# Layer-0 feature fetch: wider one-hot matmul share per group, with the vector engine's pick step paced against the indirect gathers

A Trainium2 kernel in raw Bass, reviewed for correctness before it was run.

## The reference

~~~python
import numpy as np
import jax
import jax.numpy as jnp
def _softmax(x, axis=-1):
    return jax.nn.softmax(x, axis=axis)
def _gelu(x):
    return jax.nn.gelu(x, approximate=True)
def _silu(x):
    return jax.nn.silu(x)
def _sigmoid(x):
    return jax.nn.sigmoid(x)
def _layernorm(x, axis=-1, eps=1e-05):
    m = jnp.mean(x, axis=axis, keepdims=True)
    v = jnp.var(x, axis=axis, keepdims=True)
    return (x - m) / jnp.sqrt(v + eps)
def _scatter_add(tgt, idx, src, axis=0):
    return tgt.at[idx].add(src)
def _segment_sum(src, seg, n):
    return jax.ops.segment_sum(src, seg, n)
kernel_name = 'mk_gnn_preln_d2_gnn_r8_deb663'
def setup_inputs(seed: int=0):
    np.random.seed(seed)
    _w = jnp.asarray
    def _rec_inputs():
        import jax
        import jax.numpy as jnp
        _gk = jax.random.key(seed)
        x = -0.0005121 + 1.001 * jax.random.normal(jax.random.fold_in(_gk, 1), (12500, 32), jnp.float32)
        _s = jax.random.randint(jax.random.fold_in(_gk, 2), (200000,), 0, 12500, jnp.int32)
        _d = jax.random.randint(jax.random.fold_in(_gk, 3), (200000,), 0, 12500, jnp.int32)
        _loop = jnp.arange(12500, dtype=jnp.int32)
        src = jnp.concatenate([_s, _d, _loop])
        dst = jnp.concatenate([_d, _s, _loop])
        _o = jnp.argsort(dst, stable=True)
        src = src[_o]
        dst = dst[_o]
        edge_type_86 = jax.random.randint(jax.random.fold_in(_gk, 12), (412500,), 0, 86, jnp.int32)
        return (x, src, dst, edge_type_86)
    x, src, dst, edge_type_86 = _rec_inputs()
    def _L0_gnn_setup():
        import jax, jax.numpy as jnp
        import numpy as np
        N_NODES = 12500
        N_EDGES = 200000
        DIM1 = 32
        LEAKY_SLOPE = 0.01
        key = jax.random.key(seed)
        k1, k2, k3, k4 = jax.random.split(key, 4)
        h = jax.random.normal(k1, (N_NODES, DIM1), dtype=jnp.float32)
        attn_w = jax.random.normal(k2, (2 * DIM1,), dtype=jnp.float32) * (1.0 / np.sqrt(2 * DIM1))
        src = jax.random.randint(k3, (N_EDGES,), 0, N_NODES, dtype=jnp.int32)
        dst = jax.random.randint(k4, (N_EDGES,), 0, N_NODES, dtype=jnp.int32)
        return {'h': h, 'attn_w': attn_w, 'src': src, 'dst': dst}
    _L0_gnn_all = _L0_gnn_setup()
    _L0_gnn_in = {k: v for k, v in _L0_gnn_all.items() if k in ('attn_w',)}
    del _L0_gnn_all
    def _L1_gnn_setup():
        import jax, jax.numpy as jnp
        import numpy as np
        N_NODES = 6250
        N_EDGES = 100000
        INP_DIM = 32
        OUT_DIM = 32
        ATTN_DIM = 32
        NUM_RELS = 86
        NUM_BASES = 16
        GAMMA = 0.0
        key = jax.random.key(seed)
        ks = jax.random.split(key, 12)
        return {'h': jax.random.normal(ks[0], (N_NODES, INP_DIM), jnp.float32), 'weight': jax.random.normal(ks[1], (NUM_BASES, INP_DIM, OUT_DIM), jnp.float32), 'w_comp': jax.random.normal(ks[2], (NUM_RELS, NUM_BASES), jnp.float32), 'self_loop_weight': jax.random.normal(ks[3], (INP_DIM, OUT_DIM), jnp.float32), 'A1_w': jax.random.normal(ks[4], (ATTN_DIM, INP_DIM), jnp.float32), 'A1_b': jax.random.normal(ks[5], (ATTN_DIM,), jnp.float32), 'A2_w': jax.random.normal(ks[6], (ATTN_DIM, INP_DIM), jnp.float32), 'A2_b': jax.random.normal(ks[7], (ATTN_DIM,), jnp.float32), 'rel_emb': jax.random.normal(ks[8], (NUM_RELS, ATTN_DIM), jnp.float32), 'src': jax.random.randint(ks[9], (N_EDGES,), 0, N_NODES, jnp.int32), 'dst': jax.random.randint(ks[10], (N_EDGES,), 0, N_NODES, jnp.int32), 'etype': jax.random.randint(ks[11], (N_EDGES,), 0, NUM_RELS, jnp.int32)}
    _L1_gnn_all = _L1_gnn_setup()
    _L1_gnn_in = {k: v for k, v in _L1_gnn_all.items() if k in ('weight', 'w_comp', 'self_loop_weight', 'A1_w', 'A1_b', 'A2_w', 'A2_b', 'rel_emb')}
    del _L1_gnn_all
    return {'x': x, 'src': src, 'dst': dst, 'edge_type_86': edge_type_86, 'L0_gnn_attn_w': _L0_gnn_in['attn_w'], 'L1_gnn_weight': _L1_gnn_in['weight'], 'L1_gnn_w_comp': _L1_gnn_in['w_comp'], 'L1_gnn_self_loop_weight': _L1_gnn_in['self_loop_weight'], 'L1_gnn_A1_w': _L1_gnn_in['A1_w'], 'L1_gnn_A1_b': _L1_gnn_in['A1_b'], 'L1_gnn_A2_w': _L1_gnn_in['A2_w'], 'L1_gnn_A2_b': _L1_gnn_in['A2_b'], 'L1_gnn_rel_emb': _L1_gnn_in['rel_emb']}
def reference(x, src, dst, edge_type_86, L0_gnn_attn_w, L1_gnn_weight, L1_gnn_w_comp, L1_gnn_self_loop_weight, L1_gnn_A1_w, L1_gnn_A1_b, L1_gnn_A2_w, L1_gnn_A2_b, L1_gnn_rel_emb):
    import jax
    import jax.numpy as jnp
    def _L0_gnn_ref(h, attn_w, src, dst):
        import jax, jax.numpy as jnp
        import numpy as np
        N_NODES = 12500
        N_EDGES = 200000
        DIM1 = 32
        LEAKY_SLOPE = 0.01
        N, d = h.shape
        s_src = h @ attn_w[:d]
        s_dst = h @ attn_w[d:]
        e = s_src[src] + s_dst[dst]
        e = jnp.where(e >= 0, e, LEAKY_SLOPE * e)
        m = jax.ops.segment_max(e, dst, num_segments=N)
        ex = jnp.exp(e - m[dst])
        denom = jax.ops.segment_sum(ex, dst, num_segments=N)
        alpha = ex / denom[dst]
        out = jax.ops.segment_sum(h[src] * alpha[:, None], dst, num_segments=N)
        return out
    def _L1_gnn_ref(h, weight, w_comp, self_loop_weight, A1_w, A1_b, A2_w, A2_b, rel_emb, src, dst, etype):
        import jax, jax.numpy as jnp
        import numpy as np
        N_NODES = 6250
        N_EDGES = 100000
        INP_DIM = 32
        OUT_DIM = 32
        ATTN_DIM = 32
        NUM_RELS = 86
        NUM_BASES = 16
        GAMMA = 0.0
        E = src.shape[0]
        N = h.shape[0]
        x = h[src]
        y = h[dst]
        c = w_comp[etype]
        xb = jnp.einsum('ei,bio->ebo', x, weight)
        msg = jnp.einsum('eb,ebo->eo', c, xb)
        x_hat = x @ A1_w.T + A1_b
        y_hat = y @ A2_w.T + A2_b + rel_emb[etype]
        scale = jnp.sqrt(jnp.asarray(INP_DIM, h.dtype))
        a = jnp.tanh(jax.nn.relu(jnp.sum(x_hat * y_hat, axis=-1) / scale))
        a = jnp.where(a > GAMMA, a, jnp.zeros_like(a))
        nei = jax.ops.segment_sum(a[:, None] * msg, dst, num_segments=N)
        last_e = jax.ops.segment_max(jnp.arange(E, dtype=jnp.int32), dst, num_segments=N)
        last_e = jnp.clip(last_e, 0, E - 1)
        curr = h[src[last_e]] @ self_loop_weight
        in_deg = jax.ops.segment_sum(jnp.ones((E,), h.dtype), dst, num_segments=N)
        h_new = jnp.where((in_deg > 0)[:, None], nei + curr, jnp.zeros_like(nei))
        return jax.nn.relu(h_new)
    h = jnp.maximum(_layernorm(x, axis=-1), 0.0)
    x = x + _L0_gnn_ref(h, L0_gnn_attn_w, src, dst)
    h = jnp.maximum(_layernorm(x, axis=-1), 0.0)
    x = x + _L1_gnn_ref(h, L1_gnn_weight, L1_gnn_w_comp, L1_gnn_self_loop_weight, L1_gnn_A1_w, L1_gnn_A1_b, L1_gnn_A2_w, L1_gnn_A2_b, L1_gnn_rel_emb, src, dst, edge_type_86)
    return x
_drawn_inputs = setup_inputs
def setup_inputs(seed=0):
    import zlib
    import numpy as np
    out = dict(_drawn_inputs(seed))
    spreads = {}
    factors = {}
    for name, (base, spread) in spreads.items():
        noise = np.random.default_rng([zlib.crc32(name.encode()), seed]).standard_normal(out[name].shape)
        drawn = base * np.exp(spread * noise) if base else spread * noise
        out[name] = jnp.asarray(drawn.astype(out[name].dtype))
    for name, factor in factors.items():
        out[name] = (out[name] * factor).astype(out[name].dtype)
    return out
~~~

## The kernel before

This version passed the check below.

Parts that the change does not touch are left out, as marked.

~~~python
from contextlib import ExitStack
import concourse.bass as bass
from concourse import mybir
fp32 = mybir.dt.float32
bf16 = mybir.dt.bfloat16
u32 = mybir.dt.uint32
ALU = mybir.AluOpType
ACT = mybir.ActivationFunctionType
AX = mybir.AxisListType
P = 128
N, D, E = 12500, 32, 412500
RELS, BASES = 86, 16
J = 98
NP = P * J
K = 62
GROUPS = 52
T = K * GROUPS
EP = P * T
EB = 512
NEB = EP // EB
SB = 14
SH = SB // 2
K1 = 24
GROUPS1 = T // K1
PAIRS1 = GROUPS1 // 2
KT = T - GROUPS1 * K1
NB = 4
QUADS = GROUPS // NB
F0 = D + 2
W0 = D + 2
R8 = 16
RP = -(-RELS // R8)
SLOTS = RP * R8
X1 = R8
M1 = X1 + 2 * D
W1 = M1 + R8 * D
STORED = (RP - 1) * W1 + M1 + (RELS - (RP - 1) * R8) * D
CN = 3 * D + SLOTS
CHUNKS = 7
TB = 3
JQ = J // CHUNKS
WC = RELS * D + CN
PB = 512 // D
BIG = 1.0e38
FAR = 4.0e6
SLOPE = 0.01
EPS = 1e-5
FROM, PC = 4, 4
PG = GROUPS - FROM
KP = K - PC
NA = 112
PARTS_A = NP // NA
QA, IA = 8, 14
FT = D + 1
A1, A2, A3 = PARTS_A, PARTS_A + 7, PARTS_A + 11
TOPS = PARTS_A + 15
OHB = 3
FLOOR = 2.0 ** 100
PB0 = -(-PC // OHB)
HB = -(-PC // PB0)
CHUNKS0 = PC * QA
assert PARTS_A * NA == NP and QA * IA == NA and NA == 7 * 16 and TOPS < P and FT * IA <= 512
assert 2 * (GROUPS - NB + 1) == J and PB == R8 and GROUPS1 % 2 == 0 and 0 < KT < K1
assert E <= EP and T * (P - 1) < E and N <= NP and EP % EB == 0 and J % SB == 0
class Order:
    def __init__(self, engine, sem):
        self.engine, self.sem, self.count = engine, sem, 0
    def done(self, ins):
        ins.then_inc(self.sem, 1)
        self.count += 1
        self.engine.wait_ge(self.sem, self.count)
def build(nc, x, src, dst, etype, attn_w, weight, w_comp, self_w, a1_w, a1_b, a2_w, a2_b, rel_emb, out):
    def dram(name, shape, dt=fp32):
        return nc.dram_tensor(name, shape, dt, kind="Internal").ap()
    src_d = dram("src_padded", (EP, 1), u32)
    row_d = dram("row_of_edge", (EP, 1), u32)
    rel_d = dram("relation_in_row", (EP, 1), u32)
    dst_d = dram("dst_float", (EP, 1))
    last_d = dram("last_dst_of_block", (NEB,))
    end_d = dram("end_of_partition", (1 + P,))
    feat0_d = dram("layer0_rows", (NP, F0))
    sdst_d = dram("dst_scores", (NP, 1))
    z0_d = dram("dst_score_at_starts", (EP, 1))
    r0_d = dram("layer0_scans", (EP, W0))
    table_d = dram("layer1_rows", (NP * RP, W1))
    yhat_d = dram("y_hat", (NP, D))
    z1_d = dram("y_hat_at_starts", (EP, D))
    r1_d = dram("layer1_scans", (EP, 2 * D))
    with ExitStack() as ctx:
        def sb(name, shape, dt=fp32):
            return ctx.enter_context(nc.sbuf_tensor(name, shape, dt))
        def sem(name):
            return ctx.enter_context(nc.semaphore(name))
        cont = sb("same_dst_as_before", [P, T])
        xt = sb("x_nodes", [P, J, D])
        h = sb("h_nodes", [P, J, D])
        agg = sb("aggregate_nodes", [P, J, W0])
        yhat = agg[:, :, :].rearrange("p j c -> p (j c)")[:, 0:J * D].rearrange("p (j c) -> p j c", c=D)
        shared = sb("weights_and_zeros", [P, WC + 3 * WC // 2 + K * D // 2])
        wall = shared[0:D + 1, 0:WC]
        wlow, wa, wb = (shared[:, WC + i * WC // 2:WC + (i + 1) * WC // 2].bitcast(bf16) for i in range(3))
        wlow = wlow[0:D + 1, :]
        zeros = shared[:, WC + 3 * WC // 2:WC + 3 * WC // 2 + K * D // 2]
        wbias = sb("bias_parts", [3, CN], bf16)
        ones3 = sb("ones", [3, P], bf16)
        identb = sb("identity_b", [P, P], bf16)
        basis = shared[0:BASES, WC + WC // 2:WC + WC // 2 + D * D]
        comp_t = sb("w_comp_t", [BASES, RELS])
        rel_t = sb("rel_emb_t", [D, RELS])
        a1b = sb("a1_and_bias", [D, D + 1])
        wattn = sb("attention_weights", [P, 2 * D])
        ident = sb("identity", [P, P])
        nid_u = sb("node_id_u", [P, J], u32)
        nid = sb("node_id", [P, J])
        kcnt = sb("block_of_node", [P, J])
        kblk = sb("block_index", [P, J], u32)
        ccnt = sb("count_in_block", [P, J])
        end = sb("end", [P, J])
        start = sb("start", [P, J])
        nonempty = sb("nonempty", [P, J])
        small = sb("small", [P, J])
        rstd = sb("rstd", [P, J])
        scat = sb("start_index", [P, J], u32)
        last = sb("last_edge_index", [P, J], u32)
        idx = sb("edge_row_index", [P, NB, K], u32)
        one = sb("chunk_scalars", [P, 16])
        first_u = sb("first_dst_index", [P, 1], u32)
        cedge_u = sb("first_segment_end_index", [P, 1], u32)
        cbase_u = sb("chunk_base_u", [P, 1], u32)
        prev, cnt, full, thr, cbase, cedge, y0init, mnew, mcar, e1, e2, cneg = (one[:, i:i + 1] for i in range(12))
        ylast = sb("last_y_hat", [P, D])
        row_of_part_u = sb("row_of_part_u", [P, NA], u32)
        part_u = sb("partition_u", [P, 1], u32)
        pcol = sb("partition_scalars", [P, 12])
        rel_u = sb("slot_u", [P, R8], u32)
        slots = sb("slot", [P, R8])
        rel = sb("relation_of_edge", [P, 2, K1], u32)
        crow = sb("carry_row", [P, 2 * D])
        cin = sb("carry_in", [P, 3, D + 1])
        cfix = sb("carry_fixed", [P, 2 * D])
        cnb = sb("carry_back", [P, 2, D + 1])
        LOW = 25800
        AW = LOW + T
        arena = sb("arena", [P, AW])
        sdst_e = arena[:, LOW:AW]
        def view(at, shape, dt=None):
            n = 1
            for s in shape:
                n *= s
            assert at + n <= AW
            v = arena[:, at:at + n]
            if dt is not None:
                v = v.bitcast(dt)
                shape = shape[:-1] + [shape[-1] * (2 if dt == bf16 else 1)]
            if len(shape) == 2:
                v = v.rearrange("p (a b) -> p a b", b=shape[1])
            if len(shape) == 3:
                v = v.rearrange("p (a b c) -> p a b c", b=shape[1], c=shape[2])
            return v
        place_at = [0]
        def take(shape, dt=None):
            v = view(place_at[0], shape, dt)
            n = 1
            for size in shape:
                n *= size
            place_at[0] += n
            return v
        srci, eti, dsti, dstf = (view(i * T, [T], dt) for i, dt in enumerate((u32, u32, u32, None)))
        samples = view(4 * T, [NEB])
        junk = sdst_e[:, 0:T]
        blocks = view(0, [SB, EB])
        le = view(SB * EB, [SH, EB])
        par = view(4 * T + NEB, [T], u32)
        sq0 = sdst_e[:, 0:J * D].rearrange("p (j c) -> p j c", c=D)
        rowi = eti
        z0 = view(0, [T])
        place_at[0] = 0
        g0_from_top = view(LOW - NB * K * F0, [NB, K, F0])
        g0 = [g0_from_top[:, NB - 1 - b, :, :] for b in range(NB)]
        feat0 = agg[:, :, :].rearrange("p j c -> p (j c)")[:, 0:J * F0].rearrange("p (j c) -> p j c", c=F0)
        r0 = take([K, W0])
        r0t = take([D + 1, K + 1])
        x0x = take([D, K + 1])
        e0 = take([K])
        el0 = take([K])
        neg0 = take([K])
        tm0 = take([K])
        d0 = take([2 * K])
# ... lines 189 to 194 left out
        split = [part.rearrange("p q (f i) -> p q f i", i=IA) for part in split]
        hot_e = take([PC, P // 2], bf16)
        hot = take([PC, P // 2], bf16)
        keys = [take([PG, PC // 2], bf16) for _ in range(4)]
        spare0 = h[:, :, :].rearrange("p j c -> p (j c)")
        half_a = NA // 2
        half_rows = [take([half_a, F0]), spare0[:, 0:half_a * F0].rearrange("p (a c) -> p a c", c=F0)]
        assert place_at[0] <= LOW - NB * K * F0
        best = spare0[:, 0:PC * QA * FT].rearrange("p (k q f) -> p k q f", q=QA, f=FT)
        src_p, m_p, t_p = (sdst_e[:, i * PG * PC:(i + 1) * PG * PC].rearrange("p (g k) -> p g k", k=PC).bitcast(u32)
                           for i in range(3))
        tops = sdst_e[:, 3 * PG * PC:3 * PG * PC + 4 * NA].rearrange("p (a n) -> p a n", n=NA)
        tb = view(0, [TB, RP, W1])
        place_at[0] = TB * RP * W1
# ... lines 209 to 226 left out
        ps = ctx.enter_context(nc.psum_tensor("ps", [P, 8, 512], fp32))
# ... lines 228 to 287 left out
        s_idx_first = sem("s_idx_first")
        s_idx0 = [sem(f"s_idx0_{i}") for i in range(NB)]
        s_g0 = [sem(f"s_g0_{i}") for i in range(NB)]
        s_g0_free = sem("s_g0_free")
        s_d0 = sem("s_d0")
# ... lines 293 to 305 left out
        s_r0 = sem("s_r0")
        s_r0_d = [sem(f"s_r0_d{i}") for i in range(NB)]
        s_r0_free = sem("s_r0_free")
        s_cin = sem("s_cin")
# ... lines 310 to 356 left out
        STEP = 2 * TB
        ready = [0] + list(range(TB + 1, J - 1, STEP)) + [J]
        PARTS = len(ready) - 1
# ... lines 360 to 362 left out
        AHEAD = 2 * JQ
        ZEROED = 16 * (GROUPS + J // 2)
        INDEX, START = 10, 10
# ... lines 366 to 381 left out
        def _(sp):
# ... lines 383 to 446 left out
            sp.wait_ge(s_src_d, 16)
            sp.dma_start(src_p, src_c[:, FROM * K:T].rearrange("p (g k) -> p g k", k=K)[:, :, KP:K]) \
                .then_inc(s_cols_in, 16)
            sp.wait_ge(s_index_d, 32)
# ... lines 451 to 480 left out
            for it in range(0, QUADS - 1):
                for b in range(NB):
                    store0(b, NB * it + b, it + 1)
                    clear_unused(NB * it + b)
                    sp.dma_start(idx[:, b, :], src_c[:, bass.ds((NB * it + b + NB) * K, K)]).then_inc(s_idx0[b], 16)
            for b in range(NB):
                store0(b, GROUPS - NB + b, QUADS)
                if b == 0:
                    clear_unused(GROUPS - NB)
            for b in range(2):
                sp.wait_ge(s_g0[b], 16 * (K + KP * (QUADS - 1)))
                sp.dma_start(idx[:, b, 0:K1], row_c[:, b * K1:(b + 1) * K1]).then_inc(s_idx1[b], 16)
            def store_table(b, n):
# ... lines 494 to 563 left out
        def _(pool):
# ... lines 565 to 577 left out
            def first0(b, lo=0, hi=K):
                pool.wait_ge(s_idx_first, 1)
                for k in range(lo, hi):
                    gather(g0[b][:, k, :], feat0_d, idx[:, b, k:k + 1], s_g0[b])
            first0(0)
            first0(1)
# ... lines 584 to 607 left out
            for it in range(1, QUADS):
                for b in range(NB):
                    pool.wait_ge(s_idx0[b], 16 * it)
                    pool.wait_ge(s_g0_free, NB * it + b - 1)
                    pool.nop(nofuse=True)
                    for k in range(KP):
                        gather(g0[b][:, k, :], feat0_d, idx[:, b, k:k + 1], s_g0[b])
            def fix(rows, width, all_stored, groups, turn):
                pool.wait_ge(all_stored, groups + 1)
# ... lines 617 to 656 left out
        def _(act):
# ... lines 658 to 695 left out
            def take_turned(n):
                for i in range(HB):
                    at = slice(PB0 * i, min(PB0 * i + PB0, PC))
                    act.wait_ge(s_turned, HB * n + i + 1)
                    act.activation(hot[0:TOPS, at, :], turned[i][0:TOPS, 0:at.stop - at.start, :], ACT.Copy) \
                        .then_inc(s_hot, 1)
            for g in range(GROUPS):
                if FROM <= g + 1 < GROUPS:
                    take_turned(g + 1 - FROM)
                soft0(g, g % NB, g < GROUPS - 1)
            act.wait_ge(s_cd, 1)
            act.activation(cd[0:D + 1, :], cd[0:D + 1, :], ACT.Exp).then_inc(s_cx, 1)
# ... lines 708 to 775 left out
        def _(pe):
# ... lines 777 to 788 left out
            for n in range(PG):
                pe.wait_ge(s_hot_e, n + 1)
                for k in range(PC):
                    ins = nc.tensor.matmul(turned[k // PB0][0:TOPS, k % PB0, :], hot_e[:, k, 0:TOPS], identb[:, :],
                                           start=True, stop=True)
                    if k % PB0 == PB0 - 1 or k == PC - 1:
                        ins.then_inc(s_turned, 1)
                pe.wait_ge(s_hot, HB * (n + 1))
                for k in range(PC):
                    for q in range(QA):
                        c = QA * k + q
# ... lines 800 to 860 left out
        def _(v):
# ... lines 862 to 902 left out
                done(v.tensor_reduce(small[:, at], sq0[:, at, :], AX.X, ALU.add))
                v.tensor_scalar(small[:, at], small[:, at], 1.0 / D, EPS, ALU.mult, ALU.add).then_inc(s_var, 1)
            for i, at in enumerate(halves):
                v.wait_ge(s_std, i + 1)
                done(v.reciprocal(small[:, at], rstd[:, at]))
                done(v.scalar_tensor_tensor(out=h0[:, at, :], in0=h0[:, at, :], scalar=0.0,
                                            in1=spread(small[:, at], [P, J // 2, D]), op0=ALU.max, op1=ALU.mult))
            v.wait_ge(s_src_in, 4 * 16)
            v.tensor_copy(idx[:, :, :].rearrange("p b k -> p (b k)"), srci[:, 0:NB * K]).then_inc(s_idx_first, 1)
            def weighted(half):
                w = wattn[:, half * D:(half + 1) * D].unsqueeze(1).to_broadcast([P, J, D])
                done(v.tensor_tensor(sq0, h0, w, ALU.mult))
            weighted(0)
            v.tensor_reduce(feat0[:, :, D + 1], sq0, AX.X, ALU.add).then_inc(s_feat0, 1)
            v.wait_ge(s_feat0, 1)
            weighted(1)
            v.tensor_reduce(small[:, :], sq0, AX.X, ALU.add).then_inc(s_sdst, 1)
            v.wait_ge(s_sdst, 1)
            v.wait_ge(s_in, 8 * 16)
            v.wait_ge(s_src_d, 16)
            done(v.tensor_scalar(hrow, eti, 4, None, ALU.logical_shift_right))
            done(v.scalar_tensor_tensor(out=par, in0=hrow, scalar=-float(R8), in1=eti, op0=ALU.mult, op1=ALU.add))
            v.scalar_tensor_tensor(out=rowi, in0=srci, scalar=float(RP), in1=hrow, op0=ALU.mult, op1=ALU.add) \
                .then_inc(s_row, 1)
            v.wait_ge(s_row, 1)
            done(v.tensor_copy(nidp, nid[:, :]))
            v.wait_ge(s_samples, 16)
            for j in range(J):
                done(v.tensor_scalar(counted, samples, nidp[:, j:j + 1], None, ALU.is_le, ALU.add,
                                     accum_out=kcnt[:, j:j + 1]))
            v.tensor_copy(first_u[:, :], dsti[:, 0:1])
            done(v.tensor_scalar(kcnt[:, :], kcnt[:, :], float(NEB - 1), None, ALU.min))
            v.tensor_copy(kblk[:, :], kcnt[:, :]).then_inc(s_kblk, 1)
            v.wait_ge(s_dstf, 1)
            v.tensor_tensor(cont[:, 1:T], dstf[:, 1:T], dstf[:, 0:T - 1], ALU.is_equal)
            done(v.tensor_scalar(junk, dstf, dstf[:, 0:1], None, ALU.is_equal, ALU.add, accum_out=cnt))
            v.wait_ge(s_prev, 16)
            done(v.tensor_tensor(cont[:, 0:1], dstf[:, 0:1], prev, ALU.is_equal))
            v.tensor_scalar(full, cnt, float(T), None, ALU.is_equal)
            done(v.tensor_tensor(cedge, cbase, cnt, ALU.add))
            v.tensor_tensor(thr, full, cont[:, 0:1], ALU.mult)
            done(v.tensor_scalar(cedge_u[:, :], cedge, -1.0, None, ALU.add))
            for q in range(J // SH):
                v.wait_ge(s_blk[q % 2], 16 * SH * (q // 2 + 1))
                at, half = slice(q * SH, (q + 1) * SH), q % 2 * SH
                v.tensor_tensor(le, blocks[:, half:half + SH, :], spread(nidp[:, at], [P, SH, EB]), ALU.is_le) \
                    .then_inc(s_blk_used, 1)
                v.wait_ge(s_blk_used, q + 1)
                done(v.tensor_reduce(ccnt[:, at], le, AX.X, ALU.add))
            v.scalar_tensor_tensor(out=end[:, :], in0=kcnt[:, :], scalar=float(EB), in1=ccnt[:, :], op0=ALU.mult,
                                   op1=ALU.add).then_inc(s_end, 1)
            v.wait_ge(s_end, 1)
            def starts(at):
                done(v.tensor_tensor(nonempty[:, at], start[:, at], end[:, at], ALU.is_lt))
                done(v.tensor_scalar(kcnt[:, at], nonempty[:, at], -FAR, FAR, ALU.mult, ALU.add))
                v.tensor_tensor(scat[:, at], start[:, at], kcnt[:, at], ALU.add).then_inc(s_nodeidx, 1)
            done(v.tensor_copy(start[:, 1:J], end[:, 0:J - 1]))
            starts(slice(1, J))
            v.wait_ge(s_start, 16)
            done(v.tensor_scalar(last[:, :], end[:, :], -1.0, 0.0, ALU.add, ALU.max))
            starts(slice(0, 1))
            v.wait_ge(s_w, 160)
            v.wait_ge(s_wrel, 9)
            done(v.tensor_copy(wa[0:D + 1, :], rest))
            done(v.tensor_tensor(rest, rest, wa[0:D + 1, :], ALU.subtract))
            done(v.tensor_copy(wb[0:D + 1, :], rest))
            done(v.tensor_tensor(rest, rest, wb[0:D + 1, :], ALU.subtract))
            v.tensor_copy(wlow[:, :], rest).then_inc(s_wparts, 1)
            v.wait_ge(s_wparts, 1)
            v.wait_ge(s_pool_init, 7)
            pf, at1, at2, at3, ge1, ge2, ge3, ge4, c1, c2, c3, call = (pcol[:, i:i + 1] for i in range(12))
            v.tensor_scalar(tops[:, 0, :].bitcast(u32), row_of_part_u[:, :], 4, None, ALU.logical_shift_right)
            v.tensor_scalar(tops[:, 1, :].bitcast(u32), row_of_part_u[:, :], 2, None, ALU.logical_shift_right)
            v.tensor_scalar(tops[:, 2, :].bitcast(u32), row_of_part_u[:, :], 3, None, ALU.bitwise_and)
            done(v.tensor_copy(pf, part_u[:, :]))
            done(v.tensor_scalar(tops[:, 1, :].bitcast(u32), tops[:, 1, :].bitcast(u32), 3, None, ALU.bitwise_and))
            for i, (to, first) in enumerate(((ge1, A1), (ge2, A2), (ge3, A3), (ge4, TOPS))):
                v.tensor_scalar(to, pf, float(first), None, ALU.is_ge)
                if i < 3:
                    v.tensor_scalar((at1, at2, at3)[i], pf, -float(first), None, ALU.add)
                    done(v.tensor_copy(tops[:, 3, :], tops[:, i, :].bitcast(u32)))
                    done(v.tensor_copy(tops[:, i, :], tops[:, 3, :]))
            v.tensor_copy(row_of_part, row_of_part_u[:, :]).then_inc(s_v, 1)
            order.count += 1
            v.wait_ge(s_v, order.count)
            for to, lo, hi in ((c1, ge1, ge2), (c2, ge2, ge3), (c3, ge3, ge4), (call, ge1, ge4)):
                done(v.tensor_tensor(to, lo, hi, ALU.subtract))
                done(v.tensor_scalar(to, to, FLOOR, None, ALU.mult))
            for i, (at, c) in enumerate(((at1, c1), (at2, c2), (at3, c3))):
                done(v.tensor_scalar(tops[:, i, :], tops[:, i, :], at, None, ALU.is_equal))
                done(v.tensor_scalar(tops[:, i, :], tops[:, i, :], c, None, ALU.mult))
            done(v.tensor_tensor(tops[:, 0, :], tops[:, 0, :], tops[:, 1, :], ALU.add))
            done(v.tensor_tensor(tops[:, 0, :], tops[:, 0, :], tops[:, 2, :], ALU.add))
            done(v.tensor_scalar(tops[:, 0, :], tops[:, 0, :], call, None, ALU.subtract))
            done(v.tensor_copy(split[2][96:P, :, :, :], tops[96:P, 0, :].rearrange("p (q i) -> p q i", i=IA)
                               .unsqueeze(2).to_broadcast([P - 96, QA, FT, IA])))
            v.wait_ge(s_cols_in, 16)
            done(v.tensor_scalar(m_p, src_p, 4, None, ALU.logical_shift_right))
            done(v.tensor_scalar(t_p, m_p, 9363.0, None, ALU.mult))
            done(v.tensor_scalar(t_p, t_p, 16, None, ALU.logical_shift_right))
            v.tensor_copy(keys[0], t_p)
            v.scalar_tensor_tensor(out=keys[1], in0=t_p, scalar=-7.0, in1=m_p, op0=ALU.mult, op1=ALU.add) \
                .then_inc(s_v, 1)
            order.count += 1
            v.wait_ge(s_v, order.count)
            v.tensor_scalar(t_p, src_p, 2, None, ALU.logical_shift_right)
            done(v.tensor_scalar(m_p, src_p, 3, None, ALU.bitwise_and))
            done(v.tensor_scalar(t_p, t_p, 3, None, ALU.bitwise_and))
            v.tensor_copy(keys[2], t_p)
            done(v.tensor_copy(keys[3], m_p))
            v.wait_ge(s_rows_in, 32)
            rows = [half_rows[i][0:PARTS_A, :, :].rearrange("p (q i) c -> p q c i", i=IA) for i in range(2)]
            for part in range(3):
                for i in range(2):
                    at = slice(i * QA // 2, (i + 1) * QA // 2)
                    to = split[part][0:PARTS_A, at, :, :]
                    v.tensor_copy(to[:, :, 0:D, :], rows[i][:, :, 0:D, :])
                    done(v.tensor_copy(to[:, :, D, :], rows[i][:, :, D + 1, :]))
                    if part < 2:
                        v.tensor_tensor(rows[i][:, :, 0:D, :], rows[i][:, :, 0:D, :], to[:, :, 0:D, :], ALU.subtract)
                        done(v.tensor_tensor(rows[i][:, :, D + 1, :], rows[i][:, :, D + 1, :], to[:, :, D, :],
                                             ALU.subtract))
            v.memset(pcol[:, 0:1], 0.0).then_inc(s_split, 1)
            v.wait_ge(s_z0p, 1)
            v.wait_ge(s_y0init, 16)
            v.wait_ge(s_nodeidx, 2)
            v.tensor_tensor_scan(sdst_e[:, 0:T], cont[:, :], z0p, y0init, ALU.mult, ALU.add).then_inc(s_sde, 1)
            v.wait_ge(s_sde, 1)
            v.wait_ge(s_sdp, 1)
            v.memset(m0[:, 1, K:K + 1], -BIG).then_inc(s_g0_free, 2)
            v.memset(x0x[:, :, 0:1], 0.0)
            v.memset(r0t[:, :, K:K + 1], 0.0).then_inc(s_r0_free, 1)
            v.wait_ge(s_r0_free, 1)
            def one_hot(n):
                for key, lo, hi in zip(keys, (0, A1, A2, A3), (A1, A2, A3, TOPS)):
                    ins = v.tensor_tensor(hot_e[:, :, lo:hi], spread(key[:, n, :], [P, PC, hi - lo]),
                                          row_of_part[:, 0:hi - lo].unsqueeze(1).to_broadcast([P, PC, hi - lo]),
                                          ALU.is_equal)
                ins.then_inc(s_hot_e, 1)
            def pick(n, to):
                for k in range(PC):
                    for q in range(QA):
                        c = QA * k + q
                        v.wait_ge(s_picked, CHUNKS0 * n + c + 1)
                        v.tensor_reduce(best[:, k, q, :], picked[c % OHB], AX.X, ALU.max).then_inc(s_best, 1)
                v.wait_ge(s_best, CHUNKS0 * (n + 1))
                found = best.rearrange("p k q f -> p k f q")
                v.tensor_reduce(to[:, :, 0:D], found[:, :, 0:D, :], AX.X, ALU.max)
                done(v.tensor_reduce(to[:, :, D + 1], found[:, :, D, :], AX.X, ALU.max))
            for g in range(GROUPS):
                b, u, it = g % 2, g % NB, g // NB
                ahead = FROM <= g + 1 < GROUPS
                if ahead:
                    one_hot(g + 1 - FROM)
                done(v.tensor_scalar(neg0p, cont[:, g * K:(g + 1) * K], BIG, -BIG, ALU.mult, ALU.add))
                v.tensor_copy(neg0, neg0p)
                v.tensor_copy(b0t[:, :, 0], r0t[:, 0:D, K])
                v.tensor_copy(den[:, 0:1], r0t[:, D, K:K + 1])
                v.wait_ge(s_sdp, g + 1)
                v.wait_ge(s_g0[u], 16 * (K + KP * it))
                done(v.tensor_tensor(e0, g0[u][:, :, D + 1], sdp, ALU.add))
                done(v.tensor_scalar(slope0, e0, SLOPE, None, ALU.mult))
                done(v.tensor_tensor(el0, slope0, e0, ALU.max))
                v.tensor_copy(m0[:, b, 0:1], m0[:, 1 - b, K:K + 1])
                done(v.tensor_tensor_scan(m0[:, b, 1:K + 1], neg0p, el0, m0[:, 1 - b, K:K + 1], ALU.add, ALU.max))
                v.tensor_tensor(d0[:, K:2 * K], el0, m0[:, b, 1:K + 1], ALU.subtract)
                done(v.tensor_tensor(tm0, m0[:, b, 0:K], neg0, ALU.add))
                v.tensor_tensor(d0[:, 0:K], tm0, m0[:, b, 1:K + 1], ALU.subtract).then_inc(s_d0, 1)
                v.wait_ge(s_x0, g + 1)
                v.tensor_copy(den[:, 1:K + 1], x0b)
                v.tensor_tensor(by_edge(b0t), g0[u][:, :, 0:D], spread(x0b, [P, K, D]), ALU.mult) \
                    .then_inc(s_g0_free, 1)
                v.wait_ge(s_g0_free, g + 3)
                v.wait_ge(s_x0x, g + 1)
                v.tensor_tensor_scan(r0t[:, D, :], x0x[:, 0, :], den, 0.0, ALU.mult, ALU.add)
                v.tensor_tensor_scan(flat(r0t[:, 0:D, :]), flat(x0x), flat(b0t), 0.0, ALU.mult, ALU.add) \
                    .then_inc(s_scan0, 1)
                v.wait_ge(s_scan0, g + 1)
                if ahead:
                    pick(g + 1 - FROM, g0[(g + 1) % NB][:, KP:K, :])
                v.wait_ge(s_r0, g + 1)
            F, C = D + 1, P - 1
            v.tensor_copy(cin[:, 0, :], r0t[:, :, K])
            v.tensor_copy(cin[:, 1, :], m0[:, 1, K:K + 1].to_broadcast([P, F]))
            v.tensor_scalar(cin[:, 2, :], thr.to_broadcast([P, F]), BIG, -BIG, ALU.mult, ALU.add).then_inc(s_cin, 1)
            v.tensor_scalar(cneg, cont[:, 0:1], BIG, -BIG, ALU.mult, ALU.add)
            v.memset(cd[0:F, :], 0.0)
            v.memset(cy[0:F, 0:1], -BIG)
            v.memset(cn[0:F, 0:1], 0.0)
            v.wait_ge(s_ct, 1)
            done(v.tensor_copy(ct[0:F, :], ps[0:F, 0, 0:3 * P]))
            sums, maxs, negs = (ct[0:F, i * P:i * P + C] for i in range(3))
            done(v.tensor_tensor_scan(cy[0:F, 1:P], negs, maxs, -BIG, ALU.add, ALU.max))
            done(v.tensor_tensor(cf[0:F, 0:C], cy[0:F, 0:C], negs, ALU.add))
            v.tensor_tensor(cd[0:F, 0:C], cf[0:F, 0:C], cy[0:F, 1:P], ALU.subtract)
            v.tensor_tensor(cd[0:F, P:P + C], maxs, cy[0:F, 1:P], ALU.subtract).then_inc(s_cd, 1)
            v.wait_ge(s_cx, 1)
            done(v.tensor_tensor(cf[0:F, 0:C], sums, cd[0:F, P:P + C], ALU.mult))
            v.tensor_tensor_scan(cn[0:F, 1:P], cd[0:F, 0:C], cf[0:F, 0:C], 0.0, ALU.mult, ALU.add) \
                .then_inc(s_cback, 1)
            v.wait_ge(s_cb, 1)
            done(v.tensor_copy(cnb[:, :, :], ps[:, 1, 0:2 * F].rearrange("p (a b) -> p a b", b=F)))
            done(v.tensor_tensor(mcar, cnb[:, 1, 0:1], cneg, ALU.add))
            v.wait_ge(s_crow, 16)
            done(v.tensor_tensor(mnew, crow[:, F:F + 1], mcar, ALU.max))
            v.tensor_tensor(e1, crow[:, F:F + 1], mnew, ALU.subtract)
            v.tensor_tensor(e2, mcar, mnew, ALU.subtract).then_inc(s_ce, 1)
            v.wait_ge(s_cex, 1)
            done(v.tensor_scalar(crow[:, 0:F], crow[:, 0:F], e1, None, ALU.mult))
            v.tensor_copy(cfix[:, F:F + 1], mnew)
            v.scalar_tensor_tensor(out=cfix[:, 0:F], in0=cnb[:, 0, :], scalar=e2, in1=crow[:, 0:F], op0=ALU.mult,
                                   op1=ALU.add).then_inc(s_cfix, 1)
            v.memset(hsp[:, J, :], 0.0)
            v.wait_ge(s_zero1_d, ZEROED)
            def finish(q):
                at, count = slice(ready[q], ready[q + 1]), ready[q + 1] - ready[q]
                wide = [P, count, D]
                xc, sq = centered[:, 0:count, :], squares[:, 0:count, :]
                v.wait_ge(s_agg0[q], 16 * count)
                done(v.reciprocal(small[:, at], agg[:, at, D]))
                done(v.tensor_tensor(small[:, at], small[:, at], nonempty[:, at], ALU.mult))
                done(v.tensor_tensor(sq, agg[:, at, 0:D], spread(small[:, at], wide), ALU.mult))
                done(v.tensor_tensor(xt[:, at, :], xt[:, at, :], sq, ALU.add))
                done(layer_norm(at, count, xc, sq, h[:, at, :]))
                blocks8 = hsp[:, at, :].rearrange("p j (a c) -> p j a c", c=D)
                def place(first, copies, part):
                    return v.tensor_copy(blocks8[:, :, first:first + copies, :],
                                         part.unsqueeze(2).to_broadcast([P, count, copies, D]))
                done(place(0, 3, h[:, at, :]))
                done(v.tensor_tensor(xc, h[:, at, :], blocks8[:, :, 0, :], ALU.subtract))
                done(place(3, 3, xc))
                done(v.tensor_tensor(sq, xc, blocks8[:, :, 3, :], ALU.subtract))
                place(6, 2, sq).then_inc(s_h1, 1)
                v.wait_ge(s_h1, q + 1)
            finish(0)
            v.memset(one[:, 13:14], 0.0).then_inc(s_tb_free, TB)
            v.memset(one[:, 14:15], 0.0).then_inc(s_ev_dve, 3)
            def slot(n, b):
                v.wait_ge(s_tb_free, n + 1)
                for q in (1, 3, 5):
                    wide = min(PB, RELS - q * PB) * D
                    v.wait_ge(s_pbank, 6 * n + q + 1)
                    v.tensor_copy(tb[:, b, q, M1:M1 + wide], ps[:, q, 0:wide]).then_inc(s_ev_dve, 1)
            for c in range(PARTS):
                if c == 1:
                    finish(1)
                if 1 <= c < PARTS - 1:
                    finish(c + 1)
                count = cols[c + 1] - cols[c]
                for it in range(0, count // TB):
                    for u in range(TB):
                        slot(cols[c] + TB * it + u, u)
                for u in range(count % TB):
                    slot(cols[c] + count // TB * TB + u, u)
            v.memset(one[:, 15:16], 0.0).then_inc(s_g1_free, 2)
            v.wait_ge(s_yinit, 16)
            v.memset(contx_tail[:, :, 0:1], 0.0)
            v.memset(contx[:, :, 0:1], 0.0).then_inc(s_yl, 1)
            v.memset(r1t[:, :, K1:K1 + 1], 0.0).then_inc(s_r1_free, 1)
            v.wait_ge(s_r1_free, 1)
            v.wait_ge(s_g1_free, 2)
            def messages(g, b, landed, k=K1, y=zp, same=contx, scanned=r1t):
                v.wait_ge(s_zp, g + 1)
                v.tensor_tensor_scan(flat(y), flat(same), flat(y), 0.0, ALU.mult, ALU.add).then_inc(s_z1_used, 1)
                v.wait_ge(s_z1_used, g + 1)
                v.tensor_copy(ylast[:, :], y[:, :, k])
                v.tensor_tensor(which[:, 0:k, :], spread(relp[b][:, 0:k], [P, k, R8]),
                                slots[:, :].unsqueeze(1).to_broadcast([P, k, R8]), ALU.is_equal)
                for i in range(3):
                    v.tensor_scalar(bits[i][:, 0:k], rel[:, b, 0:k], R8 >> (i + 1), None, ALU.bitwise_and)
                done(v.tensor_scalar(bits[3][:, 0:k], rel[:, b, 0:k], 1, None, ALU.bitwise_and))
                v.wait_ge(s_g1[b], landed)
                rows, part = g1[:, b, 0:k, :], pr[:, 0:k, :]
                v.tensor_tensor(part[:, :, D:D + R8], rows[:, :, 0:X1], which[:, 0:k, :], ALU.mult)
                done(v.tensor_tensor(part[:, :, 0:D], rows[:, :, X1:X1 + D], by_edge(y), ALU.mult))
                v.tensor_reduce(lg[:, 0:k], part, AX.X, ALU.add).then_inc(s_lg, 1)
                v.tensor_copy(y[:, :, 0], r1t[:, :, K1])
                for i in range(4):
                    half = (R8 >> (i + 1)) * D
                    v.nop(nofuse=True)
                    done(v.copy_predicated(rows[:, :, M1:M1 + half], spread(bits[i][:, 0:k], [P, k, half]),
                                           rows[:, :, M1 + half:M1 + 2 * half]))
# ... lines 1185 to 1218 left out
INPUTS = ["x", "src", "dst", "edge_type_86", "L0_gnn_attn_w", "L1_gnn_weight", "L1_gnn_w_comp",
          "L1_gnn_self_loop_weight", "L1_gnn_A1_w", "L1_gnn_A1_b", "L1_gnn_A2_w", "L1_gnn_A2_b", "L1_gnn_rel_emb"]
def kernel(**inputs):
# ... lines 1222 to 1226 left out
    for name in INPUTS:
        a = np.ascontiguousarray(inputs[name])
        arrays[f"in_{name}"] = a
        args.append(nc.dram_tensor(f"in_{name}", a.shape, mybir.dt.from_np(a.dtype), kind="ExternalInput").ap())
    args.append(nc.dram_tensor("out_0", (N, D), fp32, kind="ExternalOutput").ap())
# ... lines 1232 to 1235 left out
~~~

## The change

Each layer-0 group of 62 edge columns from group 4 on gets its source rows in two ways: indirect gathers from DRAM, and one-hot matmuls over an on-chip copy of the node rows. The change raises the matmul share from 4 to 6 columns for groups 4 to 51, so the GpSimd queue issues 56 gathers per group instead of 58. Halfway through `pick`, the vector engine also waits until half of that group's gathers have landed, so that the longer pick keeps pace with the gather stream.

~~~diff
--- before.py
+++ after.py
@@ -44,9 +44,9 @@
 BIG = 1.0e38
 FAR = 4.0e6
 SLOPE = 0.01
 EPS = 1e-5
-FROM, PC = 4, 4
+FROM, PC = 4, 6
 PG = GROUPS - FROM
 KP = K - PC
 NA = 112
 PARTS_A = NP // NA
@@ -1039,9 +1039,12 @@
                                           row_of_part[:, 0:hi - lo].unsqueeze(1).to_broadcast([P, PC, hi - lo]),
                                           ALU.is_equal)
                 ins.then_inc(s_hot_e, 1)
             def pick(n, to):
+                g = FROM + n
                 for k in range(PC):
+                    if k == PC // 2:
+                        v.wait_ge(s_g0[g % NB], 16 * (K + KP * (g // NB - 1) + KP // 2))
                     for q in range(QA):
                         c = QA * k + q
                         v.wait_ge(s_picked, CHUNKS0 * n + c + 1)
                         v.tensor_reduce(best[:, k, q, :], picked[c % OHB], AX.X, ALU.max).then_inc(s_best, 1)
~~~

## The check

The check is the build for the chip, then a run in the instruction-level simulator with its race detector on. The run must end, and the outputs must be finite and agree with the reference within bounds. The ways it can end:

A. it passes
B. a data race: two accesses to the same memory (SBUF, PSUM or DRAM) that nothing orders, a PSUM bank conflict among them
C. a semaphore race: a wait that different increments can meet, or an increment or clear that is not ordered with a wait and can change what the wait sees
D. deadlock or hang: instructions wait on each other for ever, whether the build finds the cycle, the simulator stops, or the run times out
E. NaN or inf turns up in an output or on the way
F. wrong values: finite, but they differ from the reference by more than the check allows
G. a read of memory that was never written or still holds another tile's data, or an access out of bounds
H. the build refuses the kernel: no space, an operand or instruction that the hardware rules do not allow, or a check of the builder such as low-precision accumulation
I. the chip stops the program with an error

## The review, before the run

**Constants.** With `PC = 6`, `KP` is 56, `PB0 = ceil(6/3) = 2`, `HB = 3` and `CHUNKS0 = 48`. The visible loops derive their bounds from these names.

**One-hot pipeline counts.** PE raises `s_turned` at k = 1, 3 and 5, three per trip. ACT waits for `HB * n + i + 1` and raises `s_hot` three times, and PE waits for `HB * (n + 1)`. `s_best` rises 48 times per trip, against `CHUNKS0 * (n + 1)`. These balance.

**PSUM.** `turned[2]` is now used. The allocation is hidden, but `PB0` is defined from `OHB`, so `HB` cannot exceed 3. The two blocks take 256 of a bank's 512 columns, as before. If `turned` shares banks with `picked`, reuse is ordered. `one_hot(n)` follows `pick(n-1)` on the vector engine, PE waits `s_hot_e`, and the picks wait for all of `s_hot`.

**SBUF.** `hot_e`, `hot` and `keys` grow by 128 + 128 + 192 = 448 words. The limit is 25800 − 8432 = 17368.
- The visible takes come to about 9800 words.
- Three bf16 split parts of 1848 words bring that to about 15400.
- This fits if `b0t` (2016 words) is in PSUM. The pairing of operands suggests that: `x0x` is in SBUF and is scanned against `b0t`, and `neg0p` is copied to SBUF before it meets `m0`. If `b0t` were in the arena, the assert could fire.
- `best` needs 1584 of 3136 words.
- `src_p`, `m_p`, `t_p` and `tops` end at 1312 of 3224.

**Tail columns.** `pick` writes `g0[...][:, KP:K, :]` while later gathers write `0:KP`, so the two are disjoint. The previous reader of that slot is three vector iterations back. `PC` is even, so the `PC // 2` bf16 packing holds.

**Deadlock.** In loop iteration g−1 the new wait needs gathers of group g. Pool needs `s_g0_free >= g - 1`, which is reached in iteration g−4. The index load follows `store0` of group g−4. Neither depends on the rest of this pick, so the wait ends.

**Numerics.** The three-way bf16 split and the max reductions are unchanged.

**Least trusted: the new wait.** The line is `v.wait_ge(s_g0[g % NB], 16 * (K + KP * (g // NB - 1) + KP // 2))`.
- For g = 4 this is 16·(62 + 0 + 28) = 1440. The semaphore stands at 992 before the group and at 1888 after it.
- The 56 gathers are issued back to back by `gather(g0[b][:, k, :], feat0_d, idx[:, b, k:k + 1], s_g0[b])`, all raising this one semaphore. Nothing orders their completions.
- The Trainium skill's DMA page says one transfer's increment is made of separate +1 writes from engines that finish independently, and that completion is not FIFO. The 448 increments can therefore come from parts of all 56 gathers. The wait names no particular set of transfers.

No data is read on its strength. The first reader of the group still waits for the full count, `v.wait_ge(s_g0[u], 16 * (K + KP * it))`, so values stay right.

The wait is still one that different increments can meet, and it is met in 48 groups. The visible waits of the earlier version appear to avoid this form. The `s_g0` waits take a whole group's count before the next group may be issued on that semaphore. `s_idx0`, `s_r0_d` and `s_agg0` are split into one semaphore per slot or part. A detector that checks semaphores as well as memory should object at the first pick, n = 0, before any output exists.

It passes only if the simulator treats one Pool queue's completions as ordered, or ignores waits that guard no data.

Chances: A 0.19, B 0.03, C 0.66, D 0.02, E 0.005, F 0.01, G 0.015, H 0.06, I 0.01.

Forecast: C

## The result

The version failed with a semaphore race.

~~~text
SemaphoreRace: DVE (I-39409) waits for semaphore $143 s_g0_0 >= 1440, which can be met by Pool (I-3607) (incremented it to 1008), Pool (I-3610) (incremented it to 1024), Pool (I-3613) (incremented it to 1040), Pool (I-3616) (incremented it to 1056), Pool (I-3619) (incremented it to 1072), Pool (I-3622) (incremented it to 1088), Pool (I-3625) (incremented it to 1104), Pool (I-3628) (incremented it to 1120), Pool (I-3631) (incremented it to 1136), Pool (I-3634) (incremented it to 1152), Pool (I-3637) (incremented it to 1168), Pool (I-3640) (incremented it to 1184), Pool (I-3643) (incremented it to 1200), Pool (I-3646) (incremented it to 1216), Pool (I-3649) (incremented it to 1232), Pool (I-3652) (incremented it to 1248), Pool (I-3655) (incremented it to 1264), Pool (I-3658) (incremented it to 1280), Pool (I-3661) (incremented it to 1296), Pool (I-3664) (incremented it to 1312), Pool (I-3667) (incremented it to 1328), Pool (I-3670) (incremented it to 1344), Pool (I-3673) (incremented it to 1360), Pool (I-3676) (incremented it to 1376), Pool (I-3679) (incremented it to 1392), Pool (I-3682) (incremented it to 1408), Pool (I-3685) (incremented it to 1424), Pool (I-3688) (incremented it to 1440) and also by Pool (I-3691) (incremented it to 1456), Pool (I-3694) (incremented it to 1472), [cut]
~~~

## The repair

A later version passed the same check. Against the failing version:

~~~diff
--- before.py
+++ after.py
@@ -1033,42 +1033,43 @@
             v.memset(x0x[:, :, 0:1], 0.0)
             v.memset(r0t[:, :, K:K + 1], 0.0).then_inc(s_r0_free, 1)
             v.wait_ge(s_r0_free, 1)
             def one_hot(n):
                 for key, lo, hi in zip(keys, (0, A1, A2, A3), (A1, A2, A3, TOPS)):
                     ins = v.tensor_tensor(hot_e[:, :, lo:hi], spread(key[:, n, :], [P, PC, hi - lo]),
                                           row_of_part[:, 0:hi - lo].unsqueeze(1).to_broadcast([P, PC, hi - lo]),
                                           ALU.is_equal)
                 ins.then_inc(s_hot_e, 1)
-            def pick(n, to):
-                g = FROM + n
-                for k in range(PC):
-                    if k == PC // 2:
-                        v.wait_ge(s_g0[g % NB], 16 * (K + KP * (g // NB - 1) + KP // 2))
+            def pick(n, lo, hi):
+                for k in range(lo, hi):
                     for q in range(QA):
                         c = QA * k + q
                         v.wait_ge(s_picked, CHUNKS0 * n + c + 1)
                         v.tensor_reduce(best[:, k, q, :], picked[c % OHB], AX.X, ALU.max).then_inc(s_best, 1)
+            def found_to(n, to):
                 v.wait_ge(s_best, CHUNKS0 * (n + 1))
                 found = best.rearrange("p k q f -> p k f q")
                 v.tensor_reduce(to[:, :, 0:D], found[:, :, 0:D, :], AX.X, ALU.max)
                 done(v.tensor_reduce(to[:, :, D + 1], found[:, :, D, :], AX.X, ALU.max))
             for g in range(GROUPS):
                 b, u, it = g % 2, g % NB, g // NB
                 ahead = FROM <= g + 1 < GROUPS
-                if ahead:
-                    one_hot(g + 1 - FROM)
                 done(v.tensor_scalar(neg0p, cont[:, g * K:(g + 1) * K], BIG, -BIG, ALU.mult, ALU.add))
                 v.tensor_copy(neg0, neg0p)
                 v.tensor_copy(b0t[:, :, 0], r0t[:, 0:D, K])
                 v.tensor_copy(den[:, 0:1], r0t[:, D, K:K + 1])
                 v.wait_ge(s_sdp, g + 1)
                 v.wait_ge(s_g0[u], 16 * (K + KP * it))
+                if g >= FROM:
+                    pick(g - FROM, PC // 2, PC)
+                    found_to(g - FROM, g0[u][:, KP:K, :])
+                if ahead:
+                    one_hot(g + 1 - FROM)
                 done(v.tensor_tensor(e0, g0[u][:, :, D + 1], sdp, ALU.add))
                 done(v.tensor_scalar(slope0, e0, SLOPE, None, ALU.mult))
                 done(v.tensor_tensor(el0, slope0, e0, ALU.max))
                 v.tensor_copy(m0[:, b, 0:1], m0[:, 1 - b, K:K + 1])
                 done(v.tensor_tensor_scan(m0[:, b, 1:K + 1], neg0p, el0, m0[:, 1 - b, K:K + 1], ALU.add, ALU.max))
                 v.tensor_tensor(d0[:, K:2 * K], el0, m0[:, b, 1:K + 1], ALU.subtract)
                 done(v.tensor_tensor(tm0, m0[:, b, 0:K], neg0, ALU.add))
                 v.tensor_tensor(d0[:, 0:K], tm0, m0[:, b, 1:K + 1], ALU.subtract).then_inc(s_d0, 1)
                 v.wait_ge(s_x0, g + 1)
@@ -1076,19 +1077,19 @@
                 v.tensor_tensor(by_edge(b0t), g0[u][:, :, 0:D], spread(x0b, [P, K, D]), ALU.mult) \
                     .then_inc(s_g0_free, 1)
                 v.wait_ge(s_g0_free, g + 3)
                 v.wait_ge(s_x0x, g + 1)
                 v.tensor_tensor_scan(r0t[:, D, :], x0x[:, 0, :], den, 0.0, ALU.mult, ALU.add)
                 v.tensor_tensor_scan(flat(r0t[:, 0:D, :]), flat(x0x), flat(b0t), 0.0, ALU.mult, ALU.add) \
                     .then_inc(s_scan0, 1)
                 v.wait_ge(s_scan0, g + 1)
                 if ahead:
-                    pick(g + 1 - FROM, g0[(g + 1) % NB][:, KP:K, :])
+                    pick(g + 1 - FROM, 0, PC // 2)
                 v.wait_ge(s_r0, g + 1)
             F, C = D + 1, P - 1
             v.tensor_copy(cin[:, 0, :], r0t[:, :, K])
             v.tensor_copy(cin[:, 1, :], m0[:, 1, K:K + 1].to_broadcast([P, F]))
             v.tensor_scalar(cin[:, 2, :], thr.to_broadcast([P, F]), BIG, -BIG, ALU.mult, ALU.add).then_inc(s_cin, 1)
             v.tensor_scalar(cneg, cont[:, 0:1], BIG, -BIG, ALU.mult, ALU.add)
             v.memset(cd[0:F, :], 0.0)
             v.memset(cy[0:F, 0:1], -BIG)
             v.memset(cn[0:F, 0:1], 0.0)
~~~

## Which parts matter

Each of these was run through the same check:

- only the part of the repair at lines 1051 to 1051 (from `v.wait_ge(s_best, CHUNKS0 * (n + 1))`) of the failing version: failed with a semaphore race, as before
- only the part of the repair at lines 1058 to 1059 (from `if ahead:`) of the failing version: deadlocked ("DeadlockException: Deadlock detected! / simulate(): machine quiescent with 54 timeline(s) still parked — deadlock: /   core 0 I-150: parked on SemWait { wait: SyncWait { sync_type: semaphore, id: 162, ant_name: Some("s_r0"), wait_mode: sem_ge_imm, wait_value: Some(4), wait_reg: None }, receive_overhead_ns: 0 }")
- the repair without its part at lines 1058 to 1059 (from `if ahead:`) of the failing version: failed with a data race ("RaceCondition: Single-core race (core 0) / WRITE(arena) without proper synchronization with prior op READ(arena) which is PE instruction #34, but this WRITE is only synchronized with PE instructions through #33. / Prior Instruction I-26698 :  PE Matmult wait:S[s_hot_e]>=1 out=[dt.float32@ps_set+2048:[[4096, 127], [1, 128]]] in=[dt.bfloat16@identity_b_set:[[128, 128], [1, 128]], dt.bfloat16@arena_set+26286:[[58048, 128], [1, 127]]] start_tensor_calc=True stop_tensor_calc=True tile_size=(128, 128) tile_position=(0, 0) ")
- the repair without its part at lines 1066 to 1066 (from `done(v.tensor_tensor(e0, g0[u][:, :, D + 1], sdp, ALU.add))`) of the failing version: deadlocked ("DeadlockException: Deadlock detected! / simulate(): machine quiescent with 54 timeline(s) still parked — deadlock: /   core 0 I-150: parked on SemWait { wait: SyncWait { sync_type: semaphore, id: 162, ant_name: Some("s_r0"), wait_mode: sem_ge_imm, wait_value: Some(4), wait_reg: None }, receive_overhead_ns: 0 }")

## Why

**The fault.** The change put this line inside `pick`, at the middle column:

`v.wait_ge(s_g0[g % NB], 16 * (K + KP * (g // NB - 1) + KP // 2))`

With `PC = 6`, `KP` is 56. The first pick is n = 0, so g = 4 and the semaphore is `s_g0[0]`. The wait value is 16·(62 + 0 + 28) = 1440, as the message prints. It is executed in vector trip 3, where `ahead` first holds.

The 62 gathers of group 0 bring `s_g0[0]` to 992. The 56 gathers of group 4 then all raise it by 16, to 1888, through `gather(g0[b][:, k, :], feat0_d, idx[:, b, k:k + 1], s_g0[b])`. The message starts its list at 1008, reaches 1440 at the 28th gather, and goes on with "and also by" 1456 and 1472.

Those gathers can be in flight together and no line shown orders their completions. A sum of 1440 therefore does not say which 28 have landed, and different increments can meet the wait.

The full-count waits do not have this weakness. `v.wait_ge(s_g0[u], 16 * (K + KP * it))` needs every increment issued so far. The next gathers on that semaphore cannot start until `pool.wait_ge(s_g0_free, NB * it + b - 1)`, which for group 8 needs 7. That value comes in vector trip 4, after its full-count wait.

**What removes it.** The repair deletes the partial wait. The second half of the pick now stands behind the existing full-count wait of its own trip, through `pick(g - FROM, PC // 2, PC)`. The second half is still held back by the gathers, but by a count that only one set of increments can reach. That is a cure, not a silencing.

**The other lines.** `found_to`, the `lo, hi` arguments and the shortened call `pick(g + 1 - FROM, 0, PC // 2)` carry the split. Adding `def found_to` alone leaves the wait in place, and that run failed with the same race.

The two edits that move `one_hot` belong together, as three runs show.
- Removing the early call alone, or leaving out the inserted block, means `one_hot` is never called. PE stops at `pe.wait_ge(s_hot_e, n + 1)` with n = 0. ACT stops in `take_turned(0)`, which stands before `soft0(3)`. In DVE's trip 3 the pick's wait on `s_picked` stands before `v.wait_ge(s_r0, g + 1)`, so DVE cannot be the one parked on `s_r0` at 4. The engine of I-150 and the line that raises `s_r0` are not visible.
- Removing the early call alone did not show the semaphore race, because ACT stops before `soft0(3)`, so DVE stops at `v.wait_ge(s_x0, g + 1)` in trip 3, ahead of the pick with the partial wait.
- Keeping both calls runs `one_hot(0)` twice in trip 3. The second call rewrites `hot_e` while the first transposes may still read it. That fits the reported race against the PE Matmult that carries `s_hot_e` >= 1; the message as printed does not name the writing instruction.

**Not settled.** No run deletes only the partial wait and its `g = FROM + n`. That is the smallest repair the evidence supports (not run): it leaves the `pick` of the passing version with the new `PC`, and the repaired version passed with `PC = 6`. No run keeps a single `one_hot` at the top of the trip with the pick split, so whether the move was needed is open.

## On a chip

Probably only the checker objects: in the lines shown no data is read on the strength of the partial wait, the first reader of the group still waits for the full count, and the count of 1440 is always reached, so the wait only paces the pick. This rests on the code; the Trainium skill's DMA page adds that a transfer's increments come from engines finishing independently, so the same wait would be unsafe if it guarded a read of the first 28 columns. No chip run is shown.

## The review in hindsight

The forecast was right, and the deciding step was "The wait names no particular set of transfers". It rested on three things the code shows: the value 1440, the levels 992 and 1888 on either side, and 56 gathers raising one semaphore with nothing ordering their completions. The tool's message gives the same 1440 and starts its list just above 992.

The review also separated two questions. It found that no data depends on the wait, "so values stay right", and did not let that decide the forecast, because a detector of semaphore races judges the wait itself. The comparison with the full-count waits on `s_g0` pointed at the form that the repair then used.

The suspicion that `b0t` might overflow the arena was left open because its allocation is not visible; the build went through. No real flaw.

## What to carry to other kernels

When a wait is added on a semaphore that several transfers in flight all raise, check whether its value is the total of everything issued so far, and whether nothing more can be issued on that semaphore before the wait is met. A value in the middle names no particular transfers, and the race detector rejected it here although the wait only paces work and, in the lines shown, guards no data. The repair that passed placed the paced work behind an existing full-count wait. When a producer call is moved in such a repair, remove the old call and add the new one together: the runs show a deadlock with neither and a data race with both.
